# A change to a kernel

A Trainium2 kernel in raw Bass. Each change is traced through the code before it is run; then its result is given, and at the end why.

## The kernel

This version passes the check below. Parts that the changes do not touch are left out, as marked.

~~~python
from contextlib import ExitStack
import numpy as np
import concourse.bass as bass
from concourse import mybir
F32 = mybir.dt.float32
I32 = mybir.dt.int32
BF16 = mybir.dt.bfloat16
ALU = mybir.AluOpType
ACT = mybir.ActivationFunctionType
AX = mybir.AxisListType
P = 128
N = 6250
D = 256
TN = 125
NT = N // TN
E = 106250
EP = 125
EC = E // EP
C = 2
UE = P * C
UNITS = (E + (UE - 1) * NT) // UE
U = 8
SU = (UNITS + U - 1) // U
Q = U * C
# ... lines 25 to 27 left out
EPAD = E + UE
KU = 4
AE = 64
RING = 3
# ... lines 32 to 49 left out
def build(nc, a, out):
    ctx = ExitStack()
    with ctx:
        def sb(name, shape, dt=F32, scope=ctx):
            return scope.enter_context(nc.sbuf_tensor(name, shape, dt))
        sems = {}
        stage = [0]
        def S(name):
            if name not in sems:
                sems[name] = nc.alloc_semaphore(name=f"{name}_{stage[0]}")
            return sems[name]
# ... lines 61 to 65 left out
        def after(eng, name, count):
            if not isinstance(count, int) or count > 0:
                eng.wait_ge(S(name), count)
        def held(eng, name):
            eng.sem_inc(S(name), 1)
# ... lines 71 to 80 stand in the diff
        rows_d = [nc.dram_tensor(f"rows{l}", [N + 1, HEADS[l] * (D // HEADS[l] + 1)], F32).ap() for l in (0, 1)]
        X = sb("X", [TN, NT, D])
        ident = sb("ident", [P, P])
# ... lines 84 to 86 left out
        unit_i = sb("unit_i", [1, KU * P], I32)
        ubase = sb("ubase", [P, KU * P])
        unit_j = sb("unit_j", [1, KU * P], I32)
# ... lines 90 to 106 left out
        def late(i, k):
            return not isinstance(i, int) or i >= k
        def xtile(t):
            return X[:, bass.ds(t, 1), :].rearrange("p o d -> p (o d)")
        def rows(l, acc, pos_i, share, sc):
            H = HEADS[l]
# ... lines 113 to 126 left out
            if l == 0:
                att = sb(p + "att", [P, 2, D], F32, sc)
                prod = sb(p + "prod", [P, 2, 2, D], F32, sc)
# ... lines 130 to 137 stand in the diff
                base = sb("base", [P, NT], F32, sc)
                ub = sb("ub", [P, KU], F32, sc)
                pad_q = sb("pad_q", [P, C], F32, sc)
                pad_row = sb("pad_row", [1, HW], F32, sc)
                below = sb("below", [EP, EC], F32, sc)
                cnt = sb("cnt", [EP, NT + 1], F32, sc)
                int_n = sb("int_n", [P, P], I32, sc)
                int_nid = sb("int_nid", [P, NT], I32, sc)
                int_base = sb("int_base", [P, NT], I32, sc)
                int_u = sb("int_u", [P, KU], I32, sc)
                uf = sb("uf", [P, KU], F32, sc)
                tile_f = sb("tile_f", [P, NT], F32, sc)
                int_tile = sb("int_tile", [P, NT], I32, sc)
# ... lines 151 to 177 left out
            with nc.Block() as block:
                @block.sync
                def _(sp):
                    def load_x(i, r):
                        sp.dma_start(X[:, bass.ds(i * GT, GT), :], a["x"][bass.ds(i * GN, GN), :].rearrange("(u p) d -> p u d", p=TN)).then_inc(S(p + f"x_in{r}"), 16)
                    if l == 0:
                        sp.dma_start(dst_t[:, :], a["dst"].rearrange("(p c) -> p c", p=EP)).then_inc(S("dst_in"), 16)
                        for i in range(4):
                            load_x(i, i)
                        sp.dma_start(src_t[:, :], a["src"].rearrange("(p c) -> p c", p=EP)).then_inc(S("src_in"), 16)
                    else:
                        sp.dma_start(wraw[:, :, :], a["L1_gnn_W1"].rearrange("(k p) n -> p k n", p=P)).then_inc(S(p + "w"), 16)
                        sp.dma_start(w2raw[:, :, :], a["L1_gnn_W2"].rearrange("(k p) n -> p k n", p=P)).then_inc(S(p + "w"), 16)
                        sp.dma_start(attc[:, :, :], a["L1_gnn_att_l"].rearrange("z (o p) -> p o z", p=P), allow_slow_non_contiguous=True).then_inc(S(p + "w"), 16)
                        sp.dma_start(attr[:, :, :], a["L1_gnn_att_r"].rearrange("z (o p) -> p o z", p=P), allow_slow_non_contiguous=True).then_inc(S(p + "w"), 16)
# ... lines 193 to 203 stand in the diff
                            held(sp, p + "x_seen")
                            load_x(i + 4, r)
# ... lines 206 to 210 left out
                    if l == 0:
# ... lines 212 to 214 left out
                            for r in range(4):
                                slot(it * 4 + (4 + r), r, it + 1)
# ... lines 217 to 223 stand in the diff
                        sp.dma_start(ubase_d.rearrange("(p k) -> p k", p=P), ub[:, :]).then_inc(S("unit_out"), 16)
                        sp.wait_ge(S("unit_out"), 32)
                        sp.dma_start(ubase[:, :], ubase_d.rearrange("(o u) -> o u", o=1).broadcast_to([P, KU * P])).then_inc(S("ubase_in"), 16)
                        sp.dma_start(unit_j[:, :], unit_d.rearrange("(o u) t -> o u t", o=1)[:, :, 1], allow_slow_non_contiguous=True).then_inc(S("unit_in"), 16)
                        sp.dma_start(unit_i[:, :], unit_d.rearrange("(o u) t -> o u t", o=1)[:, :, 0], allow_slow_non_contiguous=True).then_inc(S("unit_in"), 16)
                        sp.wait_ge(S("pad_out"), 80)
                        sp.wait_ge(S("pack_out"), 32)
# ... lines 231 to 237 left out
                def _(pool):
                    if l == 0:
                        nc.gpsimd.memset(ident[:, :], 0.0).then_inc(S("ident_zero"), 1)
# ... lines 241 to 246 left out
                        nc.gpsimd.affine_select(out=ident[:, :], in_=ident[:, :], compare_op=ALU.not_equal, fill=1.0,
# ... lines 248 to 253 left out
                        nc.gpsimd.memset(pad_hl[:, 0, :], -1.0)
                        nc.gpsimd.memset(pad_hl[:, 1, :], 0.0)
# ... lines 256 to 263 stand in the diff
                                pool.wait_ge(S(p + "added"), i - 3)
                            for u in range(GT):
                                for k in range(2):
                                    nc.gpsimd.indirect_dma_start(yg[:, i % 4, u, k, :], None, y_d,
                                                                 bass.IndirectOffsetOnAxis(ap=pos_i[:, i * GT + u, k:k + 1], axis=0)).then_inc(S(p + f"yg_in{i % 4}"), 16)
                @block.tensor
                def _(pe):
                    if l == 0:
                        pe.wait_ge(S("fills"), 1)
                        pe.wait_ge(S("attl_b"), 1)
                        for o in range(2):
                            mm = nc.tensor.matmul(bank[2][0:EP, 0:AE], attl_b[:, o, :], w1a[:, o, :], start=(o == 0), stop=(o == 1))
# ... lines 276 to 305 left out
                    if l == 0:
                        pe.wait_ge(S("counted"), NT)
                        nc.tensor.matmul(bank[3][:, 0:NT + 1], ones[0:EP, :], cnt[:, :], start=True, stop=True).then_inc(S("ptr_mm"), 1)
                @block.scalar
                def _(act):
                    if l == 0:
                        act.dma_start(wraw[:, :, 0:D], a["L0_gnn_W"].rearrange("(k p) n -> p k n", p=P)).then_inc(S(p + "w"), 16)
                        for s_, name in enumerate(("L0_gnn_att_src", "L0_gnn_att_dst")):
                            act.dma_start(att[:, s_, :], a[name].rearrange("(o h) d -> o (h d)", o=1).broadcast_to([P, D])).then_inc(S(p + "w"), 16)
# ... lines 315 to 340 left out
                def _(v):
                    if l == 0:
# ... lines 343 to 349 left out
                        nc.vector.tensor_scalar(bound[:, :], base[:, :], float(TN), None, ALU.add).then_inc(S("bound"), 1)
                        v.wait_ge(S("ue_in"), 32)
                        nc.vector.tensor_copy(attl_b[:, :, :], attl[:, :, :].broadcast_to([P, 2, EP])).then_inc(S("attl_b"), 1)
# ... lines 353 to 355 left out
                        for s_ in range(2):
                            nc.vector.tensor_tensor(prod[:, s_, :, :], wraw[:, :, 0:D], att[:, s_, :].unsqueeze(1).broadcast_to([P, 2, D]), ALU.mult).then_inc(S(p + "prod"), 1)
# ... lines 358 to 364 left out
                        nc.vector.tensor_copy(dstf[:, :], dst_t[:, :]).then_inc(S("dstf"), 1)
                        v.wait_ge(S("bound"), 1)
                        v.wait_ge(S("fills"), 1)
                        v.wait_ge(S("dstf"), 1)
# ... lines 369 to 384 left out
                    def slot(i, r, t):
                        r1 = (r - 1) % 4
# ... lines 387 to 402 left out
                        if grouped(i, 1):
                            v.wait_ge(S(p + "sd"), i)
                            nc.vector.reciprocal(rs[:, r1, :], sd[:, r1, :]).then_inc(S(p + "rs"), 1)
# ... lines 406 to 435 left out
                    if l == 0:
# ... lines 437 to 448 left out
                        step(nc.vector.tensor_tensor(starts[:, :], ends[:, :], nunit[:, :], ALU.subtract))
                        step(nc.vector.scalar_tensor_tensor(off[:, :], starts[:, :], -float(UE), ptr[:, 0:NT], ALU.mult, ALU.add))
                        step(nc.vector.tensor_tensor(ge[:, :, :], uf[:, :].unsqueeze(2).broadcast_to([P, KU, NT]),
                                                     ends[:, :].unsqueeze(1).broadcast_to([P, KU, NT]), ALU.is_ge))
                        step(nc.vector.tensor_reduce(jf[:, :], ge[:, :, :], AX.X, ALU.add))
                        step(nc.vector.tensor_scalar(jf[:, :], jf[:, :], float(NT - 1), None, ALU.min))
                        step(nc.vector.tensor_tensor(hot[:, :, :], jf[:, :].unsqueeze(2).broadcast_to([P, KU, NT]),
                                                     tile_f[:, :].unsqueeze(1).broadcast_to([P, KU, NT]), ALU.is_equal))
                        step(nc.vector.tensor_tensor(hot[:, :, :], hot[:, :, :], off[:, :].unsqueeze(1).broadcast_to([P, KU, NT]), ALU.mult))
                        step(nc.vector.tensor_reduce(sf[:, :], hot[:, :, :], AX.X, ALU.add))
                        step(nc.vector.scalar_tensor_tensor(sf2[:, :], uf[:, :], float(UE), sf[:, :], ALU.mult, ALU.add))
                        step(nc.vector.tensor_scalar(sf2[:, :], sf2[:, :], float(E), None, ALU.min))
                        nc.vector.tensor_scalar(ub[:, :], jf[:, :], float(TN), None, ALU.mult)
# ... lines 462 to 469 stand in the diff
                        nc.vector.tensor_tensor(hl[:, 0, :], dst_t[:, :], lo_i[:, :], ALU.subtract).then_inc(S("pack_made"), 1)
                        accv = acc[:, :].rearrange("p (t w) -> p t w", w=W)
                        v.wait_ge(S(p + "evac"), NG)
                        v.wait_ge(S("ubase_in"), 16)
                        nc.vector.tensor_scalar(unode[:, :], ubase[:, :], nid[:, 0:1], -1.0, ALU.add, ALU.mult)
                        nc.vector.memset(fresh[:, 0:1], 1.0)
                        step(nc.vector.tensor_tensor(fresh[:, 1:KU * P], ubase[:, 1:KU * P], ubase[:, 0:KU * P - 1], ALU.not_equal))
                        nc.vector.tensor_scalar(fresh[:, :], fresh[:, :], -0.5, 2.0 * BIG, ALU.add, ALU.mult)
        def attention(l, acc, sc):
            H = HEADS[l]
# ... lines 480 to 484 left out
            QH = Q * H
            KT = 2 if l == 0 else 1
            KM = KT + 2
# ... lines 488 to 495 stand in the diff
                wt = sb(p + "wt", [P, RING, Q, H], F32, sc)
                M = sb(p + "M", [P, MR, CP, TN], F32, sc)
            G = sb(p + "G", [P, RING, Q, HW], F32, sc)
            MB_row = sb(p + "MB", [P, RING, Q * TN + (P - TN)], F32 if l == 0 else BF16, sc)
            MB = MB_row[:, :, 0:Q * TN].rearrange("p r (q n) -> p r q n", n=TN)
            MT = sb(p + "MT", [TN, MR, CP, P], BF16, sc)
            mt_d = sb(p + "mt_d", [TN, 2, CP, P], BF16, sc)
            dloc = sb(p + "dloc", [P, RING, Q, H], F32, sc)
# ... lines 504 to 514 left out
            gone = sb(p + "gone", [TN, Q, H], F32, sc)
# ... lines 516 to 523 left out
            xs = sb(p + "xs", [P, Q, 2, H], F32, sc)
            ze = le = xs[:, :, 0, :]
            te = sb(p + "te", [P, Q, H], F32, sc)
# ... lines 527 to 532 stand in the diff
            def hot(r, q):
                row = MB_row[:, r, q * TN:q * TN + P]
                if l == 1:
                    return row
                return row.bitcast(BF16).rearrange("p (n s) -> p n s", s=2)[:, :, 1]
            def run(eng, slot):
                for i in range(2 * RING):
                    slot(i, i % RING, i // RING)
                with eng.Fori(0, BODIES - 4) as it:
                    for r in range(RING):
# ... lines 543 to 548 stand in the diff
                return (t + 1 - (k - r + RING - 1) // RING) * n
            def turn(r, k, v_):
                return ((r - k) % RING * V + v_) % MR
            def scaled_acc(k, i, u):
                return (i - k) * NA + own.index(u) + 1
            with nc.Block() as block:
                @block.sync
                def _(sp):
                    regs = [[sp.alloc_register(f"{p}start{k}_{u}") for u in range(U)] for k in range(2)]
                    def slot(i, r, t):
# ... lines 559 to 580 stand in the diff
                                s = sp.snap(regs[1][u], min_val=0, max_val=E)
                                v_ = u // 2
                                if u % 2 == 0 and late(i, 2):
                                    after(sp, p + "spread", i * V - 2 * V + (v_ + 1))
                                    held(sp, p + "spread_seen")
                                sp.dma_start(drow[:, u, :], dst_d[:, bass.ds(s, UE)]).then_inc(S(p + f"drow_in{(r - 1) % RING}"), 16)
                    run(sp, slot)
                @block.gpsimd
                def _(pool):
# ... lines 590 to 596 stand in the diff
                            if late(i, RING):
                                after(pool, p + "summed", i * U - U * RING + (u + 1))
# ... lines 599 to 611 stand in the diff
                            if v_ == 0:
                                pe.wait_ge(S(p + f"drow_in{r1}"), filled(t, r, 1, 16 * U))
                            if v_ >= 2 or late(i, 2):
                                after(pe, p + "mt_abs", i * V - V + (v_ - 1))
                            nc.tensor.matmul(bank[2 + v_ % 2][0:TN, :], ones_bf[:, :], drow[:, 2 * v_:2 * v_ + 2, :].rearrange("k u e -> k (u e)"),
                                             start=True, stop=True).then_inc(S(p + "spread"), 1)
                        def sums(k, u):
                            if not has(i, k):
# ... lines 620 to 623 left out
                            if u >= 4 or late(i, k + 1):
                                after(pe, p + "acc", i * U - k * U + (u - 3))
                            for c in range(C):
                                q = u * C + c
# ... lines 628 to 633 stand in the diff
                                src_part = G[:, r1, :, :].rearrange("p q (h w) -> p q h w", h=H)[:, :, :, DH]
                            else:
                                pe.wait_ge(S(p + "b"), i)
                                src_part = b[:, r1, :, :].rearrange("p q h -> p (q h)")
                            pe.wait_ge(S(p + "dloc"), i)
                            if late(i, 2):
                                after(pe, p + "RUN", i - 1)
                            held(pe, p + "row_seen")
                            nc.tensor.transpose(rowT_ps[:, 0:P], src_part, ident[:, :])
                            nc.tensor.transpose(rowT_ps[:, P:2 * P], dloc[:, r1, :, :].rearrange("p q h -> p (q h)"), ident[:, :]).then_inc(S(p + "rowT"), 1)
# ... lines 644 to 649 left out
                        if one:
                            pe.wait_ge(S(p + "SEL"), i)
                            held(pe, p + "sel_seen")
                            nc.tensor.transpose(selT_ps[:, 0:QH], SEL[:, :], ident[0:QH, 0:QH])
                            nc.tensor.transpose(selT_ps[:, QH:2 * QH], NEQ[:, 1:P + 1], ident[0:QH, 0:QH]).then_inc(S(p + "selT"), 1)
                        sums(2, 0)
                        sums(2, 1)
                        if one:
                            pe.wait_ge(S(p + "MB"), i * V)
                            pe.wait_ge(S(p + "RS"), i)
                            if late(i, 2):
                                after(pe, p + "top", i - 1)
                            for q in range(Q):
                                mm_ = nc.tensor.matmul(V_ps[:, q * 3 * H:(q + 1) * 3 * H], hot(r1, q), RS[:, :, q, :], start=True, stop=True)
                            mm_.then_inc(S(p + "V"), 1)
                        spread(2)
                        spread(3)
                        sums(2, 2)
                        sums(2, 3)
                        if one:
                            pe.wait_ge(S(p + "rhs"), i)
                            pe.wait_ge(S(p + "MT"), i * V)
                            if late(i, 2):
                                after(pe, p + "xs", i - 1)
                            for q in range(Q):
                                mm_ = nc.tensor.matmul(Xe_ps[:, q * 6 * H:(q + 1) * 6 * H], MT[:, turn(r, 1, q // CP), q % CP, :],
                                                       rhs[:, q // C, :, 0:KM:KM - 1, :], start=True, stop=True)
# ... lines 677 to 679 left out
                def _(act):
                    tile_regs = [[act.alloc_register(f"{p}atile{k}_{u}") for u in range(U)] for k in range(RING)]
                    def slot(i, r, t):
                        r1, r2 = (r - 1) % RING, (r - 2) % RING
                        one, two = has(i, 1), has(i, 2)
                        def place(v_):
                            if not one:
                                return
                            act.wait_ge(S(p + "spread"), i * V - V + (v_ + 1))
                            if v_ >= 2 or late(i, 2):
# ... lines 690 to 696 stand in the diff
                            if not one:
                                return
                            act.wait_ge(S(p + "mt_abs"), i * V - V + (v_ + 1))
                            if late(i, 3 if v_ < 2 else 2):
                                after(act, p + "Xe", i - 2 if v_ < 2 else i - 1)
                            nc.scalar.activation(MT[:, turn(r, 1, v_), :, :], mt_d[:, v_ % 2, :, :], ACT.Relu, bias=ones[0:TN, 0:1], scale=-1.0).then_inc(S(p + "MT"), 1)
                        def lower(k, u):
                            if u not in own or not has(i, k):
# ... lines 705 to 715 left out
                        if one:
                            act.reg_load(tile_regs[r1], unit_j[0:1, bass.ds(i * U - U, U)])
                            act.wait_ge(S(p + "rowT"), i)
# ... lines 719 to 757 left out
                        if one:
# ... lines 759 to 761 left out
                            nc.scalar.activation(c1[:, r1, :, :], delta[:, :, :], ACT.Exp).then_inc(S(p + "c1"), 1)
                    run(act, slot)
                @block.vector
                def _(v):
# ... lines 766 to 783 left out
                    nc.vector.tensor_tensor(tabr[:, :, :, :], tabf[:, :, :, :], tab[:, :, 0, :, :], ALU.subtract).then_inc(S(p + "tab"), 1)
# ... lines 785 to 787 left out
                    nc.vector.tensor_tensor(tab[:, :, 2, :, :], tabr[:, :, :, :], tab[:, :, 1, :, :], ALU.subtract).then_inc(S(p + "tab"), 1)
# ... lines 789 to 792 left out
                    def slot(i, r, t):
                        r1, r2 = (r - 1) % RING, (r - 2) % RING
                        cur, one, two = (has(i, k) for k in range(3))
# ... lines 796 to 829 left out
                        def incidence(v_):
                            if not cur:
                                return
                            if v_ == 0:
                                v.wait_ge(S(p + "dloc"), i + 1)
                                if late(i, RING):
                                    after(v, p + "V", i - RING + 1)
                            if l == 0 and late(i, RING):
                                after(v, p + "summed", i * U - U * RING + (2 * v_ + 2))
                            at = slice(v_ * CP, (v_ + 1) * CP)
                            nc.vector.tensor_tensor(MB[:, r, at, :], iota_b[:, 0:TN].unsqueeze(1).broadcast_to([P, CP, TN]),
# ... lines 841 to 858 stand in the diff
                                after(v, p + "te", i - 2)
                            nc.vector.tensor_reduce(xs[:, :, :, :].rearrange("p q k h -> p q (k h)"), Xe5, AX.X, ALU.add).then_inc(S(p + "xs"), 1)
                            src2 = G[:, r2, :, :].rearrange("p q (h w) -> p q h w", h=H)[:, :, :, DH] if l == 0 else b[:, r2, :, :]
                            v.wait_ge(S(p + "xs"), i - 1)
                            nc.vector.tensor_tensor(ze, src2, xs[:, :, 0, :], ALU.add).then_inc(S(p + "ze"), 1)
                        if one:
                            v.wait_ge(S(p + "LT"), i)
                            if late(i, 2):
                                after(v, p + "selT", i - 1)
                            nc.vector.tensor_tensor(NEQ[:, 1:P], LT[:, 1:P], LT[:, 0:P - 1], ALU.not_equal).then_inc(S(p + "NEQ"), 1)
                        if two:
# ... lines 870 to 874 left out
                        if two:
                            v.wait_ge(S(p + "le"), i - 1)
                            nc.vector.tensor_tensor(te[:, :, :], le, xs[:, :, 1, :], ALU.subtract).then_inc(S(p + "te"), 1)
# ... lines 878 to 885 left out
                        if one:
                            v.wait_ge(S(p + "RS_hi"), i)
                            nc.vector.tensor_tensor(RS[:, 2, :, :].rearrange("p q h -> p (q h)"), selT_ps[:, 0:QH], RS[:, 0, :, :].rearrange("p q h -> p (q h)"),
                                                    ALU.subtract).then_inc(S(p + "RS"), 1)
# ... lines 890 to 906 left out
                        if one:
# ... lines 908 to 925 left out
                            nc.vector.tensor_tensor(zz[:, :, :, :], units(SO)[:, :, 0:K3:C, :], adz[:, :, 0:1, :].broadcast_to([TN, U, 2, H]), ALU.add).then_inc(S(p + "zz"), 1)
# ... lines 927 to 934 left out
                            nc.vector.tensor_tensor(mres[:, :, :, :], lk[:, :, :, :], rhs[:, :, 0, KT:KM, :], ALU.subtract).then_inc(S(p + "mres"), 1)
                            if late(i, 2):
                                after(v, p + "c1", i - 1)
                            nc.vector.tensor_tensor(delta[:, :, :], lk[:, :, 0, :], lk[:, :, 1, :], ALU.subtract).then_inc(S(p + "delta"), 1)
# ... lines 939 to 941 left out
                            nc.vector.tensor_tensor(rhs[:, :, 2, KT:KM, :], mres[:, :, :, :], rhs[:, :, 1, KT:KM, :], ALU.subtract).then_inc(S(p + "rhs"), 1)
# ... lines 943 to 952 left out
        def dense_experts(acc, sc):
# ... lines 954 to 988 left out
            with nc.Block() as block:
# ... lines 990 to 1084 left out
                def _(act):
                    act.dma_start(wr[:, :, :], a["L1_ffn_Wr"].rearrange("(k p) n -> p k n", p=P)).then_inc(S(p + "sw"), 16)
                    act.dma_start(br[:, :], a["L1_ffn_br"].rearrange("(o n) -> o n", o=1).broadcast_to([TN, NX])).then_inc(S(p + "sw"), 16)
# ... lines 1088 to 1142 left out
                def _(v):
# ... lines 1144 to 1175 left out
                    def shares(g, r):
                        v.wait_ge(S(p + "lg_mm"), g + 1)
                        L = bank[7][0:TN, 256:256 + 16 * GT].rearrange("p (u n) -> p u n", u=GT)[:, :, 0:NX]
                        nc.vector.tensor_tensor(lg[:, :, :], L, br[:, :].unsqueeze(1).broadcast_to([TN, GT, NX]), ALU.add).then_inc(S(p + "lg"), 1)
# ... lines 1180 to 1182 left out
                        nc.vector.tensor_tensor(lg[:, :, :], lg[:, :, :], lmax[:, :, :].broadcast_to([TN, GT, NX]), ALU.subtract).then_inc(S(p + "lowered"), 1)
                    def normal_shares(g, r):
# ... lines 1185 to 1191 left out
                        nc.vector.tensor_tensor(cw[:, r, :, :], ex[:, :, :], es[:, :, :].broadcast_to([TN, GT, NX]), ALU.mult).then_inc(S(p + "cw"), 1)
# ... lines 1193 to 1250 left out
        def route(acc, wts, biases, lg, sc):
            NX = EXPERTS[0]
            H = HEADS[0]
# ... lines 1254 to 1274 left out
            with nc.Block() as block:
                @block.sync
                def _(sp):
# ... lines 1278 to 1285 left out
                    sp.dma_start(bo[:, :, :], a["L0_ffn_expert_b3"].unsqueeze(0).broadcast_to([P, NX, D])).then_inc(S(p + "experts_in"), 16)
# ... lines 1287 to 1291 left out
                def _(pe):
# ... lines 1293 to 1296 left out
                    def slot(i, r, t):
                        r1, r2 = (r - 1) % 2, r % 2
# ... lines 1299 to 1322 left out
                def _(act):
# ... lines 1324 to 1326 left out
                    act.dma_start(br[:, :], a["L0_ffn_router_b2"].rearrange("(o n) -> o n", o=1).broadcast_to([TN, NX])).then_inc(S(p + "w"), 16)
# ... lines 1328 to 1332 left out
                    def slot(i, r, t):
                        r1, r2 = (r - 1) % 2, r % 2
# ... lines 1335 to 1339 left out
                        if grouped(i, 1):
# ... lines 1341 to 1343 left out
                            nc.scalar.copy(xnT[:, r1, :, :], bank[r1][:, :].rearrange("p (k n) -> p k n", k=2)[:, :, 0:GN]).then_inc(S(p + "xnT"), 1)
# ... lines 1345 to 1349 left out
                def _(v):
# ... lines 1351 to 1356 left out
                    def slot(i, r, t):
                        r1 = (r - 1) % 4
                        if grouped(i, 0):
                            for u in range(GT):
                                k = i * GT + u
                                nc.vector.tensor_tensor(y[:, r % 2, u, :].rearrange("p (h w) -> p h w", h=H),
                                                        acc[:, bass.ds(k * HW, HW)].rearrange("p (h w) -> p h w", h=H)[:, :, 0:DH],
                                                        den[:, bass.ds(k * H, H)].unsqueeze(2).broadcast_to([TN, H, DH]), ALU.mult).then_inc(S(p + "y"), 1)
                        if grouped(i, 1):
                            v.wait_ge(S(p + "sd"), i)
                            nc.vector.reciprocal(rs[:, r1, :], sd[:, r1, :]).then_inc(S(p + "rs"), 1)
# ... lines 1368 to 1372 left out
                        if grouped(i, 1):
                            v.wait_ge(S(p + "rs"), i)
                            if late(i, 5):
                                v.wait_ge(S(p + "xT"), i - 4)
                                v.wait_ge(S(p + f"xs_out{r1}"), (t + (r + 3) // 4 - 1) * 16)
# ... lines 1378 to 1386 left out
                        if grouped(i, 3):
                            v.wait_ge(S(p + "lg_mm"), i - 2)
                            held(v, p + "lg_seen")
                            nc.vector.tensor_tensor(lg[:, bass.ds((i - 3) * GT, GT), :], bank[4 + (r - 1) % 2][0:TN, 0:16 * GT].rearrange("p (u n) -> p u n", u=GT)[:, :, 0:NX],
                                                    br[:, :].unsqueeze(1).broadcast_to([TN, GT, NX]), ALU.add).then_inc(S(p + "lg"), 1)
# ... lines 1392 to 1397 left out
        def sort(lg, pos_i, share, ids, tile_e, sc):
# ... lines 1399 to 1401 left out
            before = sb(p + "before", [TN, NX, NX], F32, sc)
# ... lines 1403 to 1434 left out
            with nc.Block() as block:
# ... lines 1436 to 1469 left out
                def _(v):
# ... lines 1471 to 1477 left out
                    nc.vector.tensor_tensor(lg[:, :, :], lg[:, :, :], wide(top[:, :]), ALU.subtract).then_inc(S(p + "lowered"), 1)
# ... lines 1479 to 1483 left out
                    nc.vector.tensor_tensor(lg[:, :, :], ex[:, :, :], wide(top[:, :]), ALU.subtract).then_inc(S(p + "lowered"), 1)
# ... lines 1485 to 1541 left out
        def picked_experts(acc, wts, biases, ids, tile_e, sc):
# ... lines 1543 to 1556 left out
            q_t = sb(p + "q_t", [EP, EC], F32, sc)
            ea_v = a["edge_attr_64"].rearrange("(p c) f -> p c f", p=EP)
            assert NE * EB == EC and NE <= XTILES - 2 and NE % 4 == 2
            def has(i, lag):
                return not isinstance(i, int) or lag <= i < XTILES + lag
            def late(i, k):
                return not isinstance(i, int) or i >= k
# ... lines 1564 to 1567 left out
            with nc.Block() as block:
                @block.sync
                def _(sp):
                    def slot(i, r, t):
                        if not isinstance(i, int) or i < NE:
# ... lines 1573 to 1576 left out
                        if has(i, 3):
                            sp.wait_ge(S(p + "y"), i - 2)
                            held(sp, p + "y_seen")
# ... lines 1580 to 1586 stand in the diff
                @block.gpsimd
                def _(pool):
                    for k in range(XTILES):
                        if k >= 4:
                            pool.wait_ge(S(p + "turned"), k - 3)
                        for u in range(2):
                            nc.gpsimd.indirect_dma_start(xg[:, k % 4, u, :], None, xs_d,
                                                         bass.IndirectOffsetOnAxis(ap=ids[:, 2 * k + u:2 * k + u + 1], axis=0)).then_inc(S(p + f"xg_in{k % 4}"), 16)
# ... lines 1595 to 1665 left out
                def _(v):
                    e_regs = [v.alloc_register(f"{p}dve_e{k}") for k in range(4)]
                    def slot(i, r, t):
# ... lines 1669 to 1681 left out
                        if has(i, 3):
# ... lines 1683 to 1688 left out
                            nc.vector.tensor_tensor(y[:, r3, :, :], bank[6 + r3][:, :].rearrange("p (u d) -> p u d", u=2),
                                                    bo[:, bass.ds(e, 1), :].broadcast_to([P, 2, D]), ALU.add).then_inc(S(p + "y"), 1)
                        if not isinstance(i, int) or i < NE:
# ... lines 1692 to 1697 left out
                            nc.vector.tensor_reduce(q_t[:, bass.ds(i * EB, EB)], qp[:, r % 2, :, :], AX.X, ALU.add).then_inc(S(p + "q_sum"), 1)
# ... lines 1699 to 1740 left out
~~~

## The check

Each version is built for the chip and then run in the instruction-level simulator with its race detector on. The run must end, and the outputs must be finite and agree with the reference within bounds. A version can fail by a data race, a semaphore race, a deadlock, NaN or inf, wrong values, a read of memory that it has not written, or a refusal by the build. The simulator fills memory that was never written with NaN and refuses most reads of bytes that still belong to an earlier tile.

## Change 1, to the kernel above

~~~diff
--- before.py
+++ after.py
@@ -71,10 +71,9 @@
         def copy(out_, in_):
             return nc.vector.tensor_scalar(out_, in_, 1.0, None, ALU.mult)
         bank = [ctx.enter_context(nc.psum_tensor(f"bank{k}", [P, 512], F32)) for k in range(8)]
-        pack_d = nc.dram_tensor("edge_pack", [EPAD, 2], I32).ap()
+        edge_d = nc.dram_tensor("edge_rows", [3, EPAD], F32).ap()
         dst_d = nc.dram_tensor("edge_dst", [2, EPAD], BF16).ap()
         ubase_d = nc.dram_tensor("unit_base", [KU * P], F32).ap()
-        q_d = nc.dram_tensor("edge_q", [EPAD], F32).ap()
         unit_d = nc.dram_tensor("unit_table", [KU * P, 2], I32).ap()
         xs_d = nc.dram_tensor("expert_in", [N, D], F32).ap()
         y_d = nc.dram_tensor("expert_out", [XTILES * XT, D], F32).ap()
@@ -130,8 +129,8 @@
                 src_t = sb("src_t", [EP, EC], I32, sc)
                 dst_t = sb("dst_t", [EP, EC], I32, sc)
                 dstf = sb("dstf", [EP, EC], F32, sc)
-                pack_t = sb("pack_t", [EP, EC, 2], I32, sc)
-                pad_pack = sb("pad_pack", [P, C, 2], I32, sc)
+                pack_t = sb("pack_t", [EP, 2, EC], F32, sc)
+                pad_pack = sb("pad_pack", [P, 2, C], F32, sc)
                 pad_hl = sb("pad_hl", [P, 2, C], BF16, sc)
                 lo_i = sb("lo_i", [EP, EC], I32, sc)
                 hl = sb("hl", [EP, 2, EC], BF16, sc)
@@ -193,11 +192,11 @@
                     sp.dma_start(bias[:, :], a[f"L{l}_gnn_bias"].rearrange("(o d) -> o d", o=1).broadcast_to([TN, D])).then_inc(S(p + "bias"), 16)
                     if l == 0:
                         sp.wait_ge(S("pads_set"), 1)
-                        sp.dma_start(pack_d[E:EPAD, :].rearrange("(p c) k -> p c k", p=P), pad_pack[:, :, :]).then_inc(S("pad_out"), 16)
+                        sp.dma_start(edge_d[0:2, E:EPAD].rearrange("k (p c) -> p k c", p=P), pad_pack[:, :, :]).then_inc(S("pad_out"), 16)
                         sp.dma_start(dst_d[:, E:EPAD].rearrange("k (p c) -> p k c", p=P), pad_hl[:, :, :]).then_inc(S("pad_out"), 16)
                         for k in (0, 1):
                             sp.dma_start(rows_d[k][N:N + 1, :], pad_row[:, 0:HEADS[k] * (D // HEADS[k] + 1)]).then_inc(S("pad_out"), 16)
-                        sp.dma_start(q_d[E:EPAD].rearrange("(p c) -> p c", p=P), pad_q[:, :]).then_inc(S("pad_out"), 16)
+                        sp.dma_start(edge_d[2, E:EPAD].rearrange("(p c) -> p c", p=P), pad_q[:, :]).then_inc(S("pad_out"), 16)
                     def slot(i, r, t):
                         if l == 0 and (not isinstance(i, int) or i + 4 < NG):
                             sp.wait_ge(S(p + f"x_in{r}"), t * 16 + 16)
@@ -217,7 +216,7 @@
                         for i in range(NG - 5, NG + 2):
                             slot(i, i % 4, i // 4)
                         sp.wait_ge(S("pack_made"), 1)
-                        sp.dma_start(pack_d[0:E, :].rearrange("(p c) k -> p c k", p=EP), pack_t[:, :, :]).then_inc(S("pack_out"), 16)
+                        sp.dma_start(edge_d[0:2, 0:E].rearrange("k (p c) -> p k c", p=EP), pack_t[:, :, :]).then_inc(S("pack_out"), 16)
                         sp.dma_start(dst_d[:, 0:E].rearrange("k (p c) -> p k c", p=EP), hl[:, :, :]).then_inc(S("pack_out"), 16)
                         sp.wait_ge(S("units_made"), 1)
                         sp.dma_start(unit_d.rearrange("(p k) t -> p k t", p=P), unit_t[:, :, :]).then_inc(S("unit_out"), 16)
@@ -256,8 +255,8 @@
                         nc.gpsimd.memset(ones_bf[:, :], 1.0)
                         nc.gpsimd.memset(pad_q[:, :], 0.0)
                         nc.gpsimd.memset(pad_row[:, :], 0.0)
-                        nc.gpsimd.memset(pad_pack[:, :, 0:1], N)
-                        nc.gpsimd.memset(pad_pack[:, :, 1:2].bitcast(F32), -1.0).then_inc(S("pads_set"), 1)
+                        nc.gpsimd.memset(pad_pack[:, 0, :], float(N))
+                        nc.gpsimd.memset(pad_pack[:, 1, :], -1.0).then_inc(S("pads_set"), 1)
                     else:
                         for i in range(NG):
                             if i >= 4:
@@ -462,8 +461,8 @@
                         nc.vector.tensor_copy(unit_t[:, :, 0], sf2[:, :])
                         nc.vector.tensor_copy(unit_t[:, :, 1], jf[:, :]).then_inc(S("units_made"), 1)
                         v.wait_ge(S("src_in"), 16)
-                        nc.vector.tensor_copy(pack_t[:, :, 0], src_t[:, :])
-                        nc.vector.tensor_copy(pack_t[:, :, 1].bitcast(F32), dstf[:, :])
+                        nc.vector.tensor_copy(pack_t[:, 0, :], src_t[:, :])
+                        nc.vector.tensor_copy(pack_t[:, 1, :], dstf[:, :])
                         nc.vector.tensor_scalar(lo_i[:, :], dst_t[:, :], P - 1, None, ALU.bitwise_and).then_inc(S("lo"), 1)
                         v.wait_ge(S("lo"), 1)
                         nc.vector.tensor_copy(hl[:, 1, :], lo_i[:, :])
@@ -488,8 +487,12 @@
             K3 = C + 1
             own = [u for u in range(U) if u not in FUSED[l]]
             NA = len(own)
-            pack = sb(p + "pack", [P, RING, Q, 2], I32, sc)
-            drow = sb(p + "drow", [2, U, UE], BF16, sc)
+            KR = 2 + l
+            EB0 = P // 2
+            idx = sb(p + "idx", [P, RING, Q], I32, sc)
+            in_rows = sb(p + "in_rows", [P, U * UE], BF16, sc)
+            drow = in_rows[0:2, :].rearrange("k (u e) -> k u e", u=U)
+            erow = in_rows[EB0:EB0 + KR * Q, :].bitcast(F32).rearrange("k (r e) -> k r e", e=P)
             if l == 1:
                 qe = sb(p + "qe", [P, RING, Q], F32, sc)
                 b = sb(p + "b", [P, RING, Q, H], F32, sc)
@@ -527,6 +530,7 @@
             rowT_ps = bank[0][0:QH, 0:2 * P]
             selT_ps = bank[6][:, 3 * P:3 * P + 2 * QH]
             V_ps = bank[0][:, 2 * P:2 * P + 3 * QH]
+            edge_ps = bank[0][:, 2 * P + 3 * P // 2:2 * P + 3 * P // 2 + KR * Q]
             Xe_ps = bank[6][:, 0:6 * QH]
             def sum_bank(u):
                 return bank[(4, 5, 1, 7)[u % 4]]
@@ -543,6 +547,8 @@
                         slot(it * RING + (2 * RING + r), r, it + 2)
                 for i in range(SU + LAG - 2 * RING, SU + LAG):
                     slot(i, i % RING, i // RING)
+            def ahead(i):
+                return not isinstance(i, int) or i + 1 < SU
             def has(i, lag):
                 return not isinstance(i, int) or lag <= i < SU + lag
             def filled(t, r, k, n):
@@ -559,22 +565,15 @@
                         if not has(i, 0) and not has(i, 1):
                             return
                         if late(i, RING):
-                            after(sp, p + f"rows_in{r}", filled(t, r, RING, 16 * Q))
-                            held(sp, p + "rows_seen")
-                            after(sp, p + "dloc", i - (RING - 1))
-                            held(sp, p + "dloc_seen")
-                        if l == 1 and late(i, RING):
-                            after(sp, p + "b", i - (RING - 1))
-                            held(sp, p + "slot_seen")
+                            after(sp, p + "edges", i - (RING - 1))
+                            held(sp, p + "edges_seen")
                         if has(i, 0):
                             sp.reg_load(regs[0], unit_i[0:1, bass.ds(i * U, U)])
                             for u in range(U):
                                 s = sp.snap(regs[0][u], min_val=0, max_val=E)
-                                sp.dma_start(pack[:, r, u * C:(u + 1) * C, :],
-                                             pack_d[bass.ds(s, UE), :].rearrange("(p c) k -> p c k", p=P)).then_inc(S(p + f"pack_in{r}"), 16)
-                                if l == 1:
-                                    sp.dma_start(qe[:, r, u * C:(u + 1) * C],
-                                                 q_d[bass.ds(s, UE)].rearrange("(p c) -> p c", p=P)).then_inc(S(p + f"q_in{r}"), 16)
+                                for k in range(KR):
+                                    sp.dma_start(erow[k * Q + u * C:k * Q + (u + 1) * C, r, :],
+                                                 edge_d[k, bass.ds(s, UE)].rearrange("(c p) -> c p", p=P)).then_inc(S(p + f"edge_in{r}"), 16)
                         if has(i, 1):
                             sp.reg_load(regs[1], unit_i[0:1, bass.ds(i * U - U, U)])
                             for u in range(U):
@@ -590,7 +589,8 @@
                     def slot(i, r, t):
                         if not has(i, 0):
                             return
-                        pool.wait_ge(S(p + f"pack_in{r}"), filled(t, r, 0, 16 * U))
+                        after(pool, p + "idx", i + 1)
+                        held(pool, p + "idx_seen")
                         if isinstance(i, int) and i == RING - 1:
                             pool.wait_ge(S(p + "tab"), 6)
                         for u in range(U):
@@ -599,13 +599,19 @@
                             held(pool, p + "pool_seen")
                             for q in range(u * C, (u + 1) * C):
                                 nc.gpsimd.indirect_dma_start(G[:, r, q, :], None, rows_d[l],
-                                                             bass.IndirectOffsetOnAxis(ap=pack[:, r, q, 0:1], axis=0)).then_inc(S(p + f"rows_in{r}"), 16)
+                                                             bass.IndirectOffsetOnAxis(ap=idx[:, r, q:q + 1], axis=0)).then_inc(S(p + f"rows_in{r}"), 16)
                     run(pool, slot)
                 @block.tensor
                 def _(pe):
                     def slot(i, r, t):
                         r1 = (r - 1) % RING
                         one = has(i, 1)
+                        def edges(n, rn, need):
+                            pe.wait_ge(S(p + f"edge_in{rn}"), need)
+                            if late(n, 1):
+                                after(pe, p + "dloc", n)
+                            held(pe, p + "edges_held")
+                            nc.tensor.transpose(edge_ps, erow[:, rn, :], ident[EB0:EB0 + KR * Q, EB0:EB0 + KR * Q]).then_inc(S(p + "edges"), 1)
                         def spread(v_):
                             if not one:
                                 return
@@ -628,6 +634,10 @@
                                 left = MB[:, rk, q, :] if l == 0 else M[:, turn(r, k, u // 2), q % CP, :]
                                 mm_ = nc.tensor.matmul(sum_bank(u)[0:TN, 0:HW], left, G[:, rk, q, :], start=(c == 0), stop=(c == C - 1))
                             mm_.then_inc(S(p + "summed"), 1)
+                        if isinstance(i, int) and i == 0:
+                            edges(0, 0, 16 * KR * U)
+                        if ahead(i):
+                            edges(i + 1, (r + 1) % RING, filled(t, r, -1, 16 * KR * U))
                         if one:
                             if l == 0:
                                 pe.wait_ge(S(p + f"rows_in{r1}"), filled(t, r, 1, 16 * Q))
@@ -690,7 +700,7 @@
                                 after(act, p + "MT", i * V - V + (v_ - 1))
                             for k in range(2):
                                 ins = nc.scalar.activation(mt_d[:, v_ % 2, k * C:(k + 1) * C, :],
-                                                           bank[2 + v_ % 2][0:TN, k * UE:(k + 1) * UE].rearrange("p (e c) -> p c e", c=C), ACT.Abs,
+                                                           bank[2 + v_ % 2][0:TN, k * UE:(k + 1) * UE].rearrange("p (c e) -> p c e", c=C), ACT.Abs,
                                                            bias=unode[0:TN, bass.ds(i * U - U + (2 * v_ + k), 1)])
                             ins.then_inc(S(p + "mt_abs"), 1)
                         def hit(v_):
@@ -841,18 +851,28 @@
                                                     dloc[:, r, at, 0:1].broadcast_to([P, CP, TN]), ALU.is_equal).then_inc(S(p + "MB"), 1)
                         if two:
                             v.reg_load(tile_regs[r2], unit_j[0:1, bass.ds(i * U - 2 * U, U)])
+                        def edges(n, rn, turn_):
+                            after(v, p + "edges", n + 1)
+                            if late(n, RING):
+                                v.wait_ge(S(p + f"rows_in{rn}"), turn_ * 16 * Q)
+                                after(v, p + "rowT", n - RING + 1)
+                            held(v, p + "columns_seen")
+                            nc.vector.tensor_copy(idx[:, rn, :], edge_ps[:, 0:Q]).then_inc(S(p + "idx"), 1)
+                            if l == 1:
+                                nc.vector.tensor_copy(qe[:, rn, :], edge_ps[:, 2 * Q:3 * Q]).then_inc(S(p + "qe"), 1)
+                            nc.vector.tensor_tensor(dloc[:, rn, :, :].rearrange("p (u c) h -> p u c h", u=U),
+                                                    edge_ps[:, Q:2 * Q].rearrange("p (u c) -> p u c", u=U).unsqueeze(3).broadcast_to([P, U, C, H]),
+                                                    ubase[:, bass.ds(n * U, U)].unsqueeze(2).unsqueeze(3).broadcast_to([P, U, C, H]),
+                                                    ALU.subtract).then_inc(S(p + "dloc"), 1)
+                        if isinstance(i, int) and i == 0:
+                            edges(0, 0, 0)
+                        if ahead(i):
+                            edges(i + 1, (r + 1) % RING, filled(t, r, 2, 1))
                         if one and l == 1:
                             v.wait_ge(S(p + f"rows_in{r1}"), filled(t, r, 1, 16 * Q))
-                            v.wait_ge(S(p + f"q_in{r1}"), filled(t, r, 1, 16 * U))
+                            after(v, p + "qe", i)
+                            held(v, p + "qe_seen")
                             nc.vector.tensor_tensor(b[:, r1, :, :], G[:, r1, :, DH:W], qe[:, r1, :].unsqueeze(2), ALU.add).then_inc(S(p + "b"), 1)
-                        if cur:
-                            v.wait_ge(S(p + f"pack_in{r}"), filled(t, r, 0, 16 * U))
-                            if late(i, RING):
-                                after(v, p + "rowT", i - RING + 1)
-                            nc.vector.tensor_tensor(dloc[:, r, :, :].rearrange("p (u c) h -> p u c h", u=U),
-                                                    pack[:, r, :, 1:2].bitcast(F32).rearrange("p (u c) o -> p u c o", u=U).broadcast_to([P, U, C, H]),
-                                                    ubase[:, bass.ds(i * U, U)].unsqueeze(2).unsqueeze(3).broadcast_to([P, U, C, H]),
-                                                    ALU.subtract).then_inc(S(p + "dloc"), 1)
                         if two:
                             v.wait_ge(S(p + "Xe"), i - 1)
                             if late(i, 3):
@@ -1580,7 +1600,7 @@
                             sp.dma_start(y_d[bass.ds((i - 3) * XT, XT), :].rearrange("(u p) d -> p u d", p=P), y[:, (r - 3) % 2, :, :]).then_inc(S(p + f"y_out{(r - 3) % 2}"), 16)
                     run(sp, slot)
                     sp.wait_ge(S(p + "q_sum"), NE)
-                    sp.dma_start(q_d[0:E].rearrange("(p c) -> p c", p=EP), q_t[:, :]).then_inc(S(p + "q_out"), 16)
+                    sp.dma_start(edge_d[2, 0:E].rearrange("(p c) -> p c", p=EP), q_t[:, :]).then_inc(S(p + "q_out"), 16)
                     for r in range(2):
                         sp.wait_ge(S(p + f"y_out{r}"), 16 * XTILES // 2)
                     sp.wait_ge(S(p + "q_out"), 16)
~~~

### Trace

1. Hunks in order.
 - DRAM `pack_d` and `q_d` become `edge_d [3, EPAD]` F32.
 - `pack_t` and `pad_pack` become F32, with the field before the column.
 - Pad DMAs and pads are rewritten for `edge_d`.
 - The pack DMA goes to `edge_d[0:2, 0:E]`.
 - DVE pack copies write F32.
 - In attention: `idx`, `in_rows`, `drow` on partitions 0..1, `erow` from partition 64.
 - `edge_ps` is placed in bank 0, and `ahead` is added.
 - SP waits on `edges` and loads rows into `erow`; `edge_in{r}` replaces `pack_in` and `q_in`.
 - Pool waits on `idx` and gathers by it.
 - PE gains `edges()`, a transpose at the head of each slot.
 - The ACT view becomes `(c e)`.
 - DVE gains `edges()`, producing `idx`, `qe` and `dloc` one group early.
 - The q_t store goes to `edge_d[2, 0:E]`.

2. Table writes. `edge_d[0:2, 0:E]` viewed as `p k c` is [125, 2, 850], equal to `pack_t`. The pads are [128, 2, 2], covering 256 columns. The pad increments are 1+1+2+1 DMAs = 80, which meets `sp.wait_ge(S("pad_out"), 80)`. Source ids and N = 6250 are exact in F32. Row 2 is read only for `l == 1` (KR = 3); its pads come from `pad_q` and its body from `q_t`, whose store is awaited by `q_out`. All types match, so no DMA casts.

3. Shapes in attention. `in_rows` has U*UE = 2048 bf16 = 4096 B, or 1024 F32 = 8 rows of 128; only 3 are used. `erow` covers partitions 64..95 for l=0 and 64..111 for l=1; `drow` uses 0..1, so they do not overlap. Each load writes two partitions of 128 from `"(c p) -> c p"`, 256 elements. The identity slice starts at 64 as the input does, so both transpose operands have the same start. `edge_ps` spans columns 448..480 or 448..496. `V_ps` begins at 256 with length 3*QH; the value of `HEADS` is left out, but the gap of 192 fits QH = 64.

4. Does the edge permutation break the mask? An edge is now at s + c*128 + p. `drow` stays in edge order, and ACT reads `"p (c e) -> p c e"`, which gives that same mapping. `dloc` and the gathered rows come through `erow` with q = u*C + c. Every column remains an ordered part of the sorted list, so equal destinations stay adjacent. The sums accumulate over c either way. Closed.

5. Counts. `filled(t, r, -1, n)`: r=0 gives t+1, r=1 gives t+1, r=2 gives t+2. Group i+1 sits in slot 1, 2, 0 with exactly those turns. `filled(t, r, 2, 1)` at r=0 gives t; group i-2 = 3(t-1)+1 is the t-th use of slot 1. r=1 gives t, for slot 2, and r=2 gives t+1, for slot 0. So the `idx` overwrite waits for all gathers of group i-2. The semaphore cannot be raised further by the new gathers, because Pool needs `idx` first. Each edge wait asks for the full total of 16*KR*U, as the Trainium skill's DMA page demands when DMAs share a semaphore.

6. Reuse. SP at group i waits `edges >= i-2`, i.e. group i-3 has been transposed. PE's `edges(n)` waits `dloc >= n`; `idx` and `qe` precede `dloc` on DVE, so all reads of the old `edge_ps` are done. `dloc` rewriting waits `rowT >= n-2`, which covers group n-3. `qe` for group i+1 and the read for i-1 use different slots. `b` waits on `qe >= i`. Closed.

7. Deadlock? PE slot 0 transposes group 0, then waits for `dloc >= 1`. DVE slot 0 makes it from `edges >= 1`, then waits for `edges >= 2`. SP slot 1 loads group 1 before `drow` of group 0. PE slot 1 needs group 2, which SP slot 2 issues before its `spread` wait. Middle trip i: SP reaches slot i+1 after the spreads of group i-2, made in PE slot i-1. Last: `ahead(57)` is false since SU = (464+7)//8 = 58. No cycle.

8. Bank 0 in old order. Can `edges(i+1)` on PE meet DVE's read of V from slot i-1? PE's slot i-1 ended behind `pe.wait_ge(S(p + "rhs"), i)` with its own i, and that slot's `rhs` comes after the maximum built from V on DVE. The printed waits order them as far as those lines show; the reads themselves are left out.

9. Bank 0 in the other direction. DVE in slot i reads `edge_ps[:, 0:Q]` and `edge_ps[:, Q:2*Q]` over all 128 partitions. On PE the next bank-0 write after `edges(i+1)` is `nc.tensor.transpose(rowT_ps[:, 0:P], ...)`, on partitions 0..QH-1 of the same bank. Which wait puts it after the DVE reads?
 - For l=1, `pe.wait_ge(S(p + "b"), i)`: `b` of slot i is issued on DVE after `edges(i+1)`. Ordered.
 - For l=0 the waits are `rows_in{r1}` for group i-1, `dloc >= i`, and `RUN >= i-1`.

10. The l=0 waits with numbers. Slot 1: PE transposes group 2 and raises `edges` to 3. It then waits `rows_in0 >= 256`, `dloc >= 1`; no RUN wait. DVE waits `edges >= 3`, then reads group 2's columns and raises `dloc` to 3. PE asked only for 1. Slot 10: PE transposes group 11, then asks `dloc >= 10` and `RUN >= 9`, while DVE's reads raise `dloc` to 12. The gathers awaited are for group 9, whose `idx` was produced in DVE slot 8. No chain leads from DVE's slot-i read to the transpose into `rowT_ps`.

11. Is that harmful, the bytes being disjoint (columns 0..255 against 448..479)? The Trainium skill's PSUM page says a TensorE write and a VectorE read of one bank and quadrant collide even at different columns, and must be guarded by bank. The byte contents are otherwise safe. ACT's later reading of `rowT_ps` is likewise unordered with DVE's `edge_ps` reads in l=0. A slow gather may separate them in time, but does not order them.

12. Remaining places. `tensor_copy` PSUM F32 to SBUF I32 is legal, and `tensor_tensor` has only one PSUM input. Pool touches no PSUM. V matmuls are single start/stop groups, so the new transpose clearing bank 0's bits loses no partial sum.

13. Weighing. Values, counts, reuse and progress close. The open fault is the l=0 bank 0 conflict between DVE's `edge_ps` reads and PE's `rowT_ps` write, first possible in slot 1. It depends on timing or on bank-wide checking, because the bytes are disjoint. The forecast is a bank conflict, with substantial doubt.

Verdict before the run: it fails with a data race (chance of passing: 45 in 100).

### Result

The version failed with a data race.

~~~text
PsumBankConflict: PSUM bank conflict (core 0): DVE READ(bank0) and the earlier PE WRITE(bank0) both use PSUM bank 0, partitions 0-31, and nothing orders them: the earlier instruction is PE instruction #208 and engine DVE is only synchronized with PE instructions through #206.
Prior Instruction I-3334 :  PE Matmult out=[dt.float32@bank0_set+128:[[512, 64], [1, 128]]] in=[dt.float32@ident_set:[[128, 128], [1, 128]], dt.float32@g0_dloc_set:[[192, 128], [1, 64]]] start_tensor_calc=True stop_tensor_calc=True is_transpose=True tile_size=(128, 64) tile_position=(0, 0)  update:S[g0_rowT_1]++1
Current Instruction I-5723 : DVE TensorCopy out=[dt.int32@g0_idx_set+32:[[48, 128], [1, 16]]] in=[dt.float32@bank0_set+448:[[512, 128], [1, 16]]]  update:S[g0_idx_1]++1
~~~

## Trying a fix

Step 10 found it: the read into `idx` +32 is group 2's in slot 1; PE #208 is the second `rowT_ps` transpose, reading `dloc` +0, and likely #206 is `edges(2)`. PE must wait for `dloc` of the group just transposed, which is raised after every `edge_ps` read.

~~~diff
--- before.py
+++ after.py
@@ -646,5 +646,5 @@
                                 pe.wait_ge(S(p + "b"), i)
                                 src_part = b[:, r1, :, :].rearrange("p q h -> p (q h)")
-                            pe.wait_ge(S(p + "dloc"), i)
+                            pe.wait_ge(S(p + "dloc"), i + 2 if ahead(i) else SU)
                             if late(i, 2):
                                 after(pe, p + "RUN", i - 1)
~~~

In slot i, `dloc` reaches i + 2 only after DVE has read group i+1's columns; in slots 57 and 58 the total is SU = 58. DVE's printed waits before it need only `edges`, older gathers and the previous `rowT`, so no cycle shows. ACT's `rowT_ps` read becomes ordered too. Left-out DVE calls and bank 0 readers remain a risk, as does a second fault hidden by the first. Chance of passing: 80 in 100.

The patched version passed the check.

The run confirms the wait on `dloc` with the check alone; the patched version was not run on a chip. The patch cures the fault and keeps the whole change. In layer 0 PE's `rowT_ps` transposes can no longer run before DVE's column reads for group i + 1; in layer 1 the `b` wait already gave that order. That #206 is `edges(2)` remains a guess. That the left-out DVE calls and bank 0 readers add no cycle and no second conflict rests on the passing run, not on printed lines.

## Why change 1 failed

By the Trainium skill's PSUM page, access by two engines to one bank and quadrant has to be ordered even where the columns differ. Before the change `dloc` was made from `pack` in SBUF, so its making read no PSUM and the layer 0 wait `dloc >= i` had only its own group to cover.

On a chip, an overlap raises `PSUM_COLLISION` and the read may return wrong data, by the PSUM page; whether timing makes them overlap is not run.

The trace in hindsight. Steps 9 to 11 decided it: they hold the pair of accesses, the slot and the bank rule. One side number is incomplete in step 10: "PE asked only for 1". In slot 1 `edges(2, ...)` also asks `after(pe, p + "dloc", n)` for 2; the value after the DVE reads is 3, so the finding stands. Step 8 rested on left-out reads of `V_ps`; the patched version passed with that order unchanged. Step 11's second conflict, ACT reading `rowT_ps` against DVE reading `edge_ps`, is not named by the message; in the patched version the same wait puts the transposes, and so ACT's read, after DVE's reads. The bank conflict outweighed the substantial doubt of step 13: disjoint bytes did not excuse it.

To carry over. When a new PSUM operand is placed in free columns of a bank already in use, find, for each access that another engine makes to the same bank and 32-partition quadrant, and in each layer's variant, the wait that orders it before or after the new access; disjoint columns do not help.
